# A change to a kernel

A Trainium2 kernel in raw Bass. Each change is traced through the code before it is run; then its result is given, and at the end why.

## The inputs

From the reference program:

~~~python
kernel_name = 'mk_gnn_ffn_d2_gnn_r8_8d4dd6'
~~~

The reference program's inputs, by name, type and shape:

~~~text
x: float32 [6250, 256]
src: int32 [206250]
dst: int32 [206250]
edge_attr_3: float32 [206250, 3]
L0_gnn_W: float32 [256, 256]
L0_gnn_a_src: float32 [8, 32]
L0_gnn_a_dst: float32 [8, 32]
L0_gnn_edge_W: float32 [256, 3]
L0_gnn_edge_b: float32 [256]
L0_gnn_bias: float32 [256]
L0_ffn_Wr: float32 [256, 8]
L0_ffn_br: float32 [8]
L0_ffn_ln_g: float32 [8, 256]
L0_ffn_ln_b: float32 [8, 256]
L0_ffn_W1: float32 [8, 256, 1024]
L0_ffn_b1: float32 [8, 1024]
L0_ffn_W2: float32 [8, 1024, 256]
L0_ffn_b2: float32 [8, 256]
L1_gnn_W: float32 [256, 256]
L1_gnn_attn_l: float32 [1, 8, 32]
L1_gnn_attn_r: float32 [1, 8, 32]
L1_gnn_bias: float32 [256]
L1_ffn_gate_w: float32 [256, 8]
L1_ffn_gate_b: float32 [8]
L1_ffn_w1: float32 [8, 256, 1024]
L1_ffn_b1: float32 [8, 1024]
L1_ffn_w2: float32 [8, 1024, 256]
L1_ffn_b2: float32 [8, 256]
~~~

## The kernel

This version passes the check below. Parts that the changes do not touch are left out, as marked.

~~~python
from contextlib import ExitStack
import numpy as np
import concourse.bass as bass
from concourse import mybir
F32 = mybir.dt.float32
BF16 = mybir.dt.bfloat16
I32 = mybir.dt.int32
I16 = mybir.dt.int16
ALU = mybir.AluOpType
ACT = mybir.ActivationFunctionType
AX_X = mybir.AxisListType.X
P = 128
N, D, E = 6250, 256, 206250
HEADS, DH = 8, 32
NT = -(-N // P)
NP = NT * P
ROW = D + HEADS
PROJ = D + 2 * HEADS
G = 512
CH = G // P
NG = -(-E // G)
GT = -(-NG // P)
E_FULL = (NG - 1) * G
E_LAST = E - E_FULL
W = GT * P
WIN = 32
K3 = 3 * WIN
SB = 13
COLS = SB * HEADS
MAXSLOT = NG + (N - 1) // WIN
ST = 5
TL = ST * P
MAXSTEP = -(-(MAXSLOT - 3 * SB) // (2 * SB))
RING = 5
KEEP = 3
REC = 3 * G + 1
PARTS = 12
NB = 2 * MAXSTEP + 4
LINE = 16
LINKS = 2 * SB + 2
PAD_DST = 100000
PAD16 = 30000
MASKED = -1.0e30
EPS = 1e-5
assert MAXSLOT <= (2 * MAXSTEP + 3) * SB and NB * SB <= TL and KEEP * 4 == SB - 1 and PARTS * 8 == K3
def semaphores(nc, ctx, prefix):
    taken = []
    def retire():
        nc.clear_and_free_semaphores(taken)
        nc.all_engine_barrier()
    def sem(name):
        taken.append(nc.alloc_semaphore(prefix + name))
        return taken[-1]
    ctx.callback(retire)
    return sem
def hold(eng, sem, value, passed):
    eng.wait_ge(sem, value)
    eng.sem_inc(passed, 1)
def plan_phase(nc, io, dr):
    with ExitStack() as ctx:
        sb = lambda n, s, d: ctx.enter_context(nc.sbuf_tensor("pl_" + n, s, d))
        ps = lambda n, s: ctx.enter_context(nc.psum_tensor("pl_" + n, s, F32))
        sem = semaphores(nc, ctx, "pl_")
        FULL = GT - 1
        LEFT = NG - FULL * P
# ... lines 66 to 98 left out
        N_STORES = 8 + 2 + GT + GT + 2 * ST + 6
        block = ctx.enter_context(nc.Block())
        @block.gpsimd
        def _(pool):
            nc.gpsimd.memset(one[:, :], 1.0).then_inc(s_const, 1)
            nc.gpsimd.iota(giota[:, :], pattern=[[1, W]], base=0, channel_multiplier=0,
                           allow_small_or_imprecise_dtypes=True).then_inc(s_const, 1)
            nc.gpsimd.iota(sid[:, :], pattern=[[P, ST]], base=0, channel_multiplier=1,
                           allow_small_or_imprecise_dtypes=True).then_inc(s_const, 1)
            nc.gpsimd.memset(zero[:, :], 0.0).then_inc(s_z, 1)
            nc.gpsimd.memset(zbf[:, :], 0.0).then_inc(s_z, 1)
# ... lines 110 to 122 left out
        def _(sp):
# ... lines 124 to 138 left out
            for t in range(GT):
                n = P if t < FULL else LEFT
                sp.dma_start(dr["grp"][t * P:t * P + n, :, 1, :],
                             d16[0:n, t, :].unsqueeze(1).to_broadcast([n, PARTS, G])).then_inc(s_st, 16)
            for c in range(ST):
                sp.wait_ge(s_es, c + 1)
# ... lines 145 to 157 left out
        def _(act):
# ... lines 159 to 165 left out
            for j in range(7):
                act.dma_start(dr["agg"][j * 7 * P:(j + 1) * 7 * P, :].rearrange("(p j) d -> p (j d)", p=P), zero[:, :]).then_inc(s_st, 16)
            act.dma_start(dr["agg"][NP:NP + WIN, :], zero[0:WIN, 0:ROW]).then_inc(s_st, 16)
            act.dma_start(dr["hp"][NP:NP + WIN, :, :].rearrange("n c d -> n (c d)"), zbf[:, :]).then_inc(s_st, 16)
            act.dma_start(dr["a2p"][NP:NP + WIN, :, :].rearrange("n c d -> n (c d)"), zbf[:, 0:3 * HEADS]).then_inc(s_st, 16)
            act.dma_start(dr["nsf"][0:1].rearrange("(a b) -> a b", a=1), zero[0:1, 0:1]).then_inc(s_st, 16)
            act.wait_ge(s_attr, 16 * (FULL + 2))
            for t in range(GT):
                nc.scalar.copy(part[:, t, 0:3, :], attr[:, t, :, :].rearrange("p e c -> p c e")).then_inc(s_hi, 1)
            act.wait_ge(s_ones, 2)
            for t in range(GT):
                act.wait_ge(s_res, t + 1)
                nc.scalar.copy(part[:, t, 4:7, :], attr[:, t, :, :].rearrange("p e c -> p c e")).then_inc(s_mid, 1)
            for t in range(GT):
                n = P if t < FULL else LEFT
# ... lines 181 to 183 left out
        def _(pe):
            pe.wait_ge(s_const, 3)
            pe.wait_ge(s_row, 1)
            for n in range(5):
                mm = nc.tensor.matmul(ps_b[:, n, :], one[0:1, :], grow[0:1, n, :], start=True, stop=True)
            mm.then_inc(s_bc, 1)
        @block.vector
        def _(v):
            steps = [0]
            def done(ins):
                steps[0] += 1
                ins.then_inc(s_chain, 1)
                v.wait_ge(s_chain, steps[0])
            def tt(o, a, b, op):
                done(nc.vector.tensor_tensor(o, a, b, op))
            def ts(o, a, s1, s2, *ops):
                done(nc.vector.tensor_scalar(o, a, s1, s2, *ops))
            def whole(o, i, m, a):
                ts(o, i, m, a, ALU.mult, ALU.add)
                ts(o, o, 12582912.0, None, ALU.add)
                ts(o, o, -12582912.0, None, ALU.add)
# ... lines 205 to 210 left out
            FIRST, LAST, CUM, EXCL, LIN, LNK = 1, 5, 0, 2, 3, 4
# ... lines 212 to 250 left out
            def leftovers(t):
                v.wait_ge(s_hi, t + 1)
                seen = attr[:, t, :, :].rearrange("p e c -> p c e")
                nc.vector.tensor_tensor(seen, seen, part[:, t, 0:3, :], ALU.subtract).then_inc(s_res, 1)
            v.wait_ge(s_in, 32)
            nc.vector.tensor_scalar(d16[:, :, :], dst_i[:, :, :], float(PAD16), None, ALU.min).then_inc(s_d16, 1)
# ... lines 257 to 269 left out
def node_phase(nc, io, dr, layer):
    first = layer == 0
    with ExitStack() as ctx:
        sb = lambda n, s, d: ctx.enter_context(nc.sbuf_tensor(f"n{layer}_" + n, s, d))
        ps = lambda n, s: ctx.enter_context(nc.psum_tensor(f"n{layer}_" + n, s, F32))
        sem = semaphores(nc, ctx, f"n{layer}_")
        U = 7
# ... lines 277 to 301 left out
        ps_w = ps("ps_w", [P, 2, 512])
# ... lines 303 to 313 left out
        def _(sp):
# ... lines 315 to 328 left out
            for t in range(NT):
                k = t % U
                sp.wait_ge(s_row, t + 1)
                sp.dma_start(dr["table"][t * P:(t + 1) * P, :], row[:, k, 0:ROW]).then_inc(s_st[k], 16)
                if first:
                    sp.wait_ge(s_p2, t + 1)
# ... lines 335 to 374 left out
            def turn(t):
                pe.wait_ge(s_xg, t + 1)
                if t >= 2:
                    pe.wait_ge(s_xts, t - 1)
                for c in range(2):
                    mm = nc.tensor.transpose(ps_x[:, t % 2, c * P:(c + 1) * P], xg[:, t % U, c * P:(c + 1) * P], ident[:, :])
                mm.then_inc(s_xt, 1)
            def project(t):
                pe.wait_ge(s_xts, t + 1)
                if t >= 2:
                    pe.wait_ge(s_row, t - 1)
                for c in range(2):
                    mm = nc.tensor.matmul(ps_h[:, t % 2, 0:PROJ], xt[:, t % U, c, :], w[:, c, :], start=(c == 0), stop=(c == 1))
                mm.then_inc(s_h, 1)
# ... lines 389 to 396 left out
        def _(act):
            act.wait_ge(s_wt, 1)
            if first:
                nc.scalar.copy(w[:, :, 0:D], ps_x[:, 0:2, 0:D]).then_inc(s_wtr, 1)
            else:
                nc.scalar.copy(w_tr[:, :, :], ps_x[:, 0:2, 0:D]).then_inc(s_wtr, 1)
                nc.scalar.copy(w[:, :, 0:D], w_in[:, :, :]).then_inc(s_wtr, 1)
            act.wait_ge(s_wa, 1)
            nc.scalar.copy(w[:, :, D:PROJ], ps_w[:, :, 0:2 * HEADS]).then_inc(s_wtr, 1)
            act.wait_ge(s_wtr, 2 if first else 3)
            act.sem_inc(s_wrdy, 1)
            act.wait_ge(s_var, 1)
            nc.scalar.activation(std[:, :], var[:, :], ACT.Sqrt, bias=eps[:, 0:1]).then_inc(s_std, 1)
            def copy_x(t):
                act.wait_ge(s_xt, t + 1)
                nc.scalar.copy(xt[:, t % U, :, :], ps_x[:, t % 2, 0:D].rearrange("p (c n) -> p c n", c=2)).then_inc(s_xts, 1)
            def copy_h(t):
                k = t % U
                act.wait_ge(s_h, t + 1)
                if t >= U:
                    act.wait_ge(s_st[k], n_st * (t // U))
                    act.wait_ge(s_r1 if first else s_a2, t - U + 1)
                if first:
                    nc.scalar.copy(halves(hp[:, k, 0, :]), heads(ps_h[:, t % 2, 0:D])).then_inc(s_p0, 1)
                nc.scalar.copy(row[:, k, :], ps_h[:, t % 2, 0:PROJ]).then_inc(s_row, 1)
            copy_x(0)
            copy_x(1)
# ... lines 424 to 428 left out
        def _(v):
            steps = [0]
            def done(ins):
                steps[0] += 1
                ins.then_inc(s_chain, 1)
                v.wait_ge(s_chain, steps[0])
# ... lines 435 to 457 left out
            def normalise(t):
                if t >= U:
                    v.wait_ge(s_xt, t - U + 1)
                nc.vector.tensor_scalar(xg[:, t % U, :], xs[:, t, :], mean[:, t:t + 1], rstd[:, t:t + 1],
                                        ALU.subtract, ALU.mult).then_inc(s_xg, 1)
            def parts(t):
                k = t % U
                v.wait_ge(s_row, t + 1)
                v.wait_ge(s_p0, t + 1)
                if t >= U:
                    v.wait_ge(s_p2, t - U + 1)
                nc.vector.tensor_tensor(halves(hr[:, k, :]), heads(row[:, k, 0:D]), halves(hp[:, k, 0, :]), ALU.subtract).then_inc(s_r1, 1)
                v.wait_ge(s_r1, t + 1)
                nc.vector.tensor_copy(hp[:, k, 1, :], hr[:, k, :]).then_inc(s_p1, 1)
            def logits(t):
                v.wait_ge(s_row, t + 1)
                nc.vector.tensor_copy(a2f[:, t, :], row[:, t % U, ROW:PROJ]).then_inc(s_a2, 1)
            for t in range(3):
                normalise(t)
# ... lines 477 to 486 left out
                v.wait_ge(s_a2s, 1)
                done(nc.vector.tensor_tensor(a2r[:, :, :], a2f[:, :, :], a2p[:, :, 0, :], ALU.subtract))
                nc.vector.tensor_copy(a2p[:, :, 1, :], a2r[:, :, :]).then_inc(s_a2s, 1)
                v.wait_ge(s_a2s, 2)
                nc.vector.tensor_tensor(a2p[:, :, 2, :], a2r[:, :, :], a2p[:, :, 1, :], ALU.subtract).then_inc(s_a2s, 1)
def edge_phase(nc, io, dr, layer):
    first = layer == 0
    with ExitStack() as ctx:
        sb = lambda n, s, d: ctx.enter_context(nc.sbuf_tensor(f"e{layer}_" + n, s, d))
        ps = lambda n, s: ctx.enter_context(nc.psum_tensor(f"e{layer}_" + n, s, F32))
        sem = semaphores(nc, ctx, f"e{layer}_")
        OHW = SB * CH * WIN
        SELW = SB * WIN
        WIDE = 2 * COLS - HEADS
        PAD_M = P - WIN
        ident = sb("ident", [P, P], F32)
        one = sb("one", [1, P], F32)
        nbi = sb("nbi", [1, 4], I32)
        nods = sb("nods", [1, NB, LINE], I32)
        q3 = sb("q3", [P, 1], F32)
        miota = sb("miota", [P, WIN], F32)
        pm = sb("pm", [P, WIN], F32)
        eidx = sb("eidx", [P, 2, SB, 2 * CH], I32)
        ns = sb("ns", [P, 2, SB + 1], F32)
        nid = sb("nid", [K3, 2, SB], F32)
        dn = sb("dn", [P, SB, CH], F32)
        dd = sb("dd", [P, SB], F32)
        oh = sb("oh", [P, 2, OHW + PAD_M], F32)
        sel = sb("sel", [P, 2, SELW + PAD_M], F32)
        ohT = sb("ohT", [K3, 2, G], BF16)
        rows = sb("rows", [P, 2, SB, CH, ROW], F32)
# ... lines 518 to 532 left out
        res = sb("res", [P, KEEP + 1, ROW], F32)
# ... lines 534 to 536 left out
        if first:
            hp = sb("hp", [K3, RING, D], BF16)
            w_st = sb("w_st", [4, D], F32)
            w_rest = sb("w_rest", [4, D], F32)
            w_part = sb("w_part", [4, 3, D], BF16)
            w_enc = sb("w_enc", [K3, D], BF16)
            adst = sb("adst", [P, 2], F32)
            hmask = sb("hmask", [P, 2, HEADS], F32)
            hwide = sb("hwide", [P, 2, WIDE], F32)
            encr = sb("encr", [P, 2, G], F32)
            u = sb("u", [P, 2, 2, G], F32)
            lk, fmax, near = sb("lk", [COLS, G], F32), sb("fmax", [COLS, G], F32), mx
            nodes, lags = miota, pm
            ps_enc = ps("ps_enc", [P, 512])
            ps_hd = ps("ps_hd", [P, 2, 512])
        else:
            aw = sb("aw", [K3, RING, WIDE], BF16)
            ps_k, ps_f, ps_i = ps("ps_k", [P, 512]), ps("ps_f", [P, 512]), ps("ps_i", [P, 512])
            lk, fmax, near = ps_k[0:COLS, :], ps_f[0:COLS, :], ps_f[0:COLS, :]
            nodes, lags = ps_i[:, 0:WIN], ps_i[:, WIN:2 * WIN]
        ps_X = ps("ps_X", [P, 512])
        ps_o = ps("ps_o", [P, 512])
        ps_w = ps("ps_w", [P, 2, CH, P])
        ps_s = ps("ps_s", [P, 512])
        s_nb, s_const, s_w, s_wp, s_we, s_init, s_ready = (sem(n) for n in ("nb", "const", "w", "wp", "we", "init", "ready"))
        s_ld = [sem(f"ld{r}") for r in range(RING)]
        s_ei, s_ns, s_fr, s_rows = ([sem(f"{n}{k}") for k in range(2)] for n in ("ei", "ns", "fr", "rows"))
        s_nid, s_dn, s_oht, s_enc, s_hd, s_relu, s_u, s_us, s_xa = (sem(n) for n in ("nid", "dn", "oht", "enc", "hd", "relu", "u", "us", "xa"))
        s_X, s_y, s_lk, s_f, s_b, s_turn, s_q, s_f8, s_mr, s_mc, s_al, s_d, s_col, s_phi, s_phb, s_cf, s_m = (
            sem(n) for n in ("X", "y", "lk", "f", "b", "turn", "q", "f8", "mr", "mc", "al", "d", "col", "phi", "phb", "cf", "m"))
        s_z, s_exp, s_wt, s_wc, s_sc, s_cs, s_o, s_ev, s_out = (sem(n) for n in ("z", "exp", "wt", "wc", "sc", "cs", "o", "ev", "out"))
        s_pv, s_pp, s_pa, s_ps, s_pg = (sem(n) for n in ("pv", "pp", "pa", "ps", "pg"))
        N_LD = 32
        N_TAB = 48
        N_ROWS = 16 * SB * CH
        EV0, O0 = 10, SB
        CF, PH = 2 * COLS, 2 * COLS + 2
        PER = 2 if first else 1
        row_of = lambda tile: tile[0:1, :].rearrange("a (h x) -> a h x", h=HEADS)
        def ring(s):
            return s % 4 if s < 12 else 4
        def loads_of(b, s):
            return b * (3 * N_LD) + (s // 4 + 1) * N_LD if s < 12 else b * N_LD + N_LD
        def kept(s):
            return s % KEEP if s < SB - 1 else KEEP
        def behind(s):
            return 5 if s < 4 else 4 if s < 12 else SB
        def steps_of(eng):
            eng.wait_ge(s_nb, N_TAB)
            return eng.value_load(nbi[0:1, 0:1], min_val=1, max_val=MAXSTEP)
        def numbers(eng, table, b, top):
            why = "the planning stage writes only groups and starts of windows that lie inside their arrays"
            _, vals = nc.values_load_multi_w_load_instructions(table[0:1, bass.ds(b, 1), 0:SB].rearrange("a b s -> a (b s)"),
                                                               engines=[eng.engine], min_val=0, max_val=top,
                                                               skip_runtime_bounds_check_because=why)
            return [nc.s_assert_within(x, 0, top, skip_runtime_bounds_check_because=why) for x in vals]
        block = ctx.enter_context(nc.Block())
        @block.sync
        def _(sp):
# ... lines 596 to 609 left out
            def tables(t, k):
                with nc.allow_non_contiguous_dma(reason="an edge's numbers go to the partition that its row goes to"):
                    sp.dma_start(eidx[:, k, :, :], dr["eslot"][bass.ds(t, SB), :, :].rearrange("t p c -> p t c")).then_inc(s_ei[k], 16)
                sp.dma_start(ns[:, k, :], dr["nsf"][bass.ds(t, SB + 1)].partition_broadcast(P)).then_inc(s_ns[k], 16)
            def flags(t, k):
                sp.dma_start(fr[:, k, :], dr["rec"][bass.ds(t, SB), :].unsqueeze(1).to_broadcast([SB, HEADS, REC])).then_inc(s_fr[k], 16)
                sp.dma_start(link[0:1, k, 0:HEADS * LINKS].rearrange("a (h x) -> a h x", h=HEADS)[:, :, 1:LINKS - 1],
                             dr["flg"][bass.ds(t, SB), :].rearrange("(a t) c -> a (t c)", a=1).unsqueeze(1).to_broadcast([1, HEADS, 2 * SB])
                             ).then_inc(s_fr[k], 16)
            def load(r, g, n):
                if first:
                    sp.dma_start(at[:, r, :, :].rearrange("q c e -> q (c e)"),
                                 dr["grp"][bass.ds(g, 1), :, :, :].rearrange("a m c e -> a m (c e)").to_broadcast([K3 // PARTS, PARTS, 2 * G])
                                 ).then_inc(s_ld[r], 16)
                    sp.dma_start(hp[:, r, :], dr["hp"][bass.ds(n, WIN), :, :].rearrange("n p d -> (n p) d")).then_inc(s_ld[r], 16)
                else:
                    sp.dma_start(at[:, r, 1, :], dr["grp"][bass.ds(g, 1), 0, 1, :].to_broadcast([K3, G])).then_inc(s_ld[r], 16)
                    with nc.allow_non_contiguous_dma(reason="eight logits of a node's three parts"):
                        sp.dma_start(aw[:, r, COLS - HEADS:COLS], dr["a2p"][bass.ds(n, WIN), :, :].rearrange("n p d -> (n p) d")).then_inc(s_ld[r], 16)
            sp.wait_ge(s_ready, 1)
            for b in range(2):
# ... lines 631 to 649 left out
            def phase(b, k):
                n = b + 2
                groups, starts = numbers(sp, grps, n, NG - 1), numbers(sp, nods, n, NP)
                for s in range(SB):
                    t = b * SB + (2 * SB + s)
                    hold(sp, s_hd if first else s_xa, t * PER - (behind(s) - 1) * PER, s_ps)
                    load(ring(s), groups[s], starts[s])
                    if s == 2:
                        hold(sp, s_z, b + 1, s_ps)
                        flags(b * SB + 2 * SB, k)
                    if s == 6:
                        hold(sp, s_lk, b + 2, s_ps)
                        hold(sp, s_dn, b * 2 + 4, s_ps)
                        tables(b * SB + 3 * SB, 1 - k)
# ... lines 664 to 670 left out
        def _(pool):
# ... lines 672 to 676 left out
            nc.gpsimd.iota(miota[:, :], pattern=[[1, WIN]], base=0, channel_multiplier=0,
                           allow_small_or_imprecise_dtypes=True).then_inc(s_const, 1)
            nc.gpsimd.iota(pm[:, :], pattern=[[-1, WIN]], base=0, channel_multiplier=1,
                           allow_small_or_imprecise_dtypes=True).then_inc(s_const, 1)
            nc.gpsimd.iota(q3[:, :], pattern=[[0, 1]], base=0, channel_multiplier=1,
                           allow_small_or_imprecise_dtypes=True).then_inc(s_const, 1)
            if first:
                nc.gpsimd.memset(hmask[:, :, :], 1.0).then_inc(s_const, 1)
# ... lines 685 to 690 left out
            def gather(k, s):
                for j in range(CH):
                    pool.indirect_dma_start(rows[:, k, s, j, :], None, dr["table"][:, :],
                                            bass.IndirectOffsetOnAxis(eidx[:, k, s, j:j + 1], 0)).then_inc(s_rows[k], 16)
# ... lines 695 to 699 left out
            def phase(b, k, turn):
                hold(pool, s_ei[k], turn * 16 + 16, s_pg)
                for s in range(SB):
                    hold(pool, s_o, b * SB + (O0 + s + 1), s_pg)
                    gather(k, s)
# ... lines 705 to 709 left out
        def _(pe):
# ... lines 711 to 715 left out
            def enc(b, s, h):
# ... lines 717 to 724 left out
                nc.tensor.matmul(ps_enc[:, :], w_enc[:, h * P:(h + 1) * P], at[:, ring(s), 0, :].bitcast(BF16),
                                 start=True, stop=True).then_inc(s_enc, 1)
                nc.tensor.matmul(ps_hd[:, h, :], hp[:, ring(s), h * P:(h + 1) * P], ohT[:, par(s), :],
                                 start=True, stop=True).then_inc(s_hd, 1)
            def free_scores(b):
                if not (isinstance(b, int) and b == 0):
                    hold(pe, s_lk, b, s_pp)
            def score(b, s):
                hold(pe, s_us, b * SB + (s + 1), s_pp)
                nc.tensor.matmul(ps_X[0:COLS, :], hwide[:, 0, COLS - HEADS * (s + 1):2 * COLS - HEADS * (s + 1)], u[:, par(s), 0, :],
                                 start=(s == 0), stop=False, skip_group_check=True).then_inc(s_xa, 1)
            def score_owner(b, s):
                hold(pe, s_oht, b * SB + (s + 1), s_pp)
                nc.tensor.matmul(ps_X[0:COLS, :], aw[:, ring(s), COLS - HEADS * (s + 1):2 * COLS - HEADS * (s + 1)], ohT[:, par(s), :],
                                 start=(s == 0), stop=False, skip_group_check=True).then_inc(s_xa, 1)
            def products(b):
                for s in range(SB):
# ... lines 742 to 756 left out
            def logits(b):
                hold(pe, s_al, b + 1, s_pp)
                for j in range(CH):
                    mm = nc.tensor.matmul(ps_X[0:COLS, j * P:(j + 1) * P], alog[:, j, :], ident[:, :],
                                          start=False, stop=True, skip_group_check=True)
                mm.then_inc(s_X, 1)
            def turned(b):
                hold(pe, s_b, b + 1, s_pp)
                nc.tensor.transpose(ps_s[0:1, 0:COLS], bmax[:, 0:1], ident[0:COLS, 0:COLS])
                nc.tensor.transpose(ps_s[0:1, COLS:2 * COLS], bmax[:, G - 1:G], ident[0:COLS, 0:COLS]).then_inc(s_turn, 1)
            def columns(b):
                hold(pe, s_mc, b + 1, s_pp)
                for n in range(2):
                    nc.tensor.matmul(ps_s[0:COLS, CF + n:CF + n + 1], mcol[0:1, n, :], one[0:1, 0:1], start=True, stop=True)
                hold(pe, s_phi, b + 1, s_pp)
                nc.tensor.matmul(ps_s[:, PH:PH + HEADS], one[0:1, :], phi[0:1, :], start=True, stop=True).then_inc(s_col, 1)
            def weights(b, k):
                hold(pe, s_exp, b + 1, s_pp)
                for j in range(CH):
                    mm = nc.tensor.transpose(ps_w[:, k, j, 0:COLS], wT[:, j * P:(j + 1) * P], ident[0:COLS, 0:COLS])
                mm.then_inc(s_wt, 1)
            def total(b, k, s):
                t = b * SB + s
                hold(pe, s_sc, t + 1, s_pp)
                hold(pe, s_ev, t + EV0, s_pp)
                for j in range(CH):
                    at_j = (s * CH + j) * WIN
                    nc.tensor.matmul(ps_o[:, 0:ROW], oh[:, k, at_j:at_j + P], rows[:, k, s, j, :], start=(j == 0), stop=False)
                if s == 0:
                    hold(pe, s_cs, b * 2 + 2, s_pp)
                seen = cs[:, :] if s == 0 else res[:, kept(s - 1), :]
                nc.tensor.matmul(ps_o[:, 0:ROW], sel[:, k, s * WIN:s * WIN + P], seen, start=False, stop=True).then_inc(s_o, 1)
            def phase(b, k, pre, turn):
                m, n = b + 1, b + 2
                for s in range(SB):
                    total(b, k, s)
                    if pre and s == 2:
                        free_scores(n)
                    if first and pre:
                        for h in range(2):
                            enc(n, s, h)
                            if h == 0 and s >= 2:
                                score(n, s - 2)
                    if turn and s == 1:
                        logits(m)
                    if not first and pre and s >= 2:
                        score_owner(n, s - 2)
                    if turn and s == 4:
                        turned(m)
                    if turn and s == 7:
                        columns(m)
                    if turn and s == 10:
                        weights(m, 1 - k)
                if pre:
                    for s in range(SB - 2, SB):
                        if first:
                            score(n, s)
                        else:
                            score_owner(n, s)
# ... lines 816 to 833 left out
        def _(act):
            act.wait_ge(s_ready, 1)
            act.sem_inc(s_ev, EV0)
            def relu(b, s):
                t = b * SB + s
                for h in range(2):
                    hold(act, s_enc, t * 2 + (h + 1), s_pa)
                    nc.scalar.activation(encr[:, h, :], ps_enc[:, :], ACT.Relu).then_inc(s_relu, 1)
            def sources(b, k, turn):
                hold(act, s_rows[k], turn * N_ROWS + N_ROWS, s_pa)
                nc.scalar.copy(alog[:, :, :].rearrange("p j (s h) -> p s j h", h=HEADS), rows[:, k, :, :, D:ROW]).then_inc(s_al, 1)
            def leak(b):
                hold(act, s_X, b + 1, s_pa)
                nc.scalar.activation(y[:, :], ps_X[0:COLS, :], ACT.Copy, scale=0.2).then_inc(s_y, 1)
            def fade(b):
                hold(act, s_d, b + 1, s_pa)
                nc.scalar.activation(phi[0:1, :], dphi[0:1, :], ACT.Exp).then_inc(s_phi, 1)
            def power(b):
                hold(act, s_z, b + 1, s_pa)
                nc.scalar.activation(wT[:, :], z[:, :], ACT.Exp).then_inc(s_exp, 1)
            def place(b, k):
                hold(act, s_wt, b + 1, s_pa)
                nc.scalar.copy(rows[:, k, :, :, D:ROW], ps_w[:, k, :, 0:COLS].rearrange("p j (s h) -> p s j h", h=HEADS)).then_inc(s_wc, 1)
            def evict(b, s):
                hold(act, s_o, b * SB + (s + 1 + O0), s_pa)
                nc.scalar.copy(res[0:WIN, kept(s), :], ps_o[0:WIN, 0:ROW]).then_inc(s_ev, 1)
            def store(b, s, start):
                t = b * SB + s
                hold(act, s_ev, t + (1 + EV0), s_pa)
                if not isinstance(t, int) or t > 0:
                    hold(act, s_out, t * 16, s_pa)
                act.dma_start(dr["agg"][bass.ds(start, WIN), :], res[0:WIN, kept(s), :]).then_inc(s_out, 16)
            def phase(b, k, pre, turn, turns):
                m, n = b + 1, b + 2
                starts = numbers(act, nods, b, NP)
                for s in range(SB):
                    evict(b, s)
                    if first and pre:
                        relu(n, s)
                    store(b, s, starts[s])
                    if turn and s == 1:
                        sources(m, 1 - k, turns)
                        leak(m)
                    if turn and s == 6:
                        fade(m)
                    if turn and s == 9:
                        power(m)
                    if turn and s == 10:
                        place(m, 1 - k)
# ... lines 883 to 902 left out
        def _(v):
            steps = [0]
            def done(ins):
                steps[0] += 1
                ins.then_inc(s_init, 1)
                v.wait_ge(s_init, steps[0])
# ... lines 909 to 921 left out
                done(nc.vector.memset(hwide[:, :, :], 0.0))
                done(nc.vector.memset(w_enc[:, :], 0.0))
                done(nc.vector.tensor_copy(hwide[:, :, COLS - HEADS:COLS], hmask[:, :, :]))
                v.sem_inc(s_ready, 1)
                v.wait_ge(s_w, 16 * (8 + HEADS))
                done(nc.vector.tensor_copy(w_part[:, 0, :], w_st[:, :]))
                done(nc.vector.tensor_tensor(w_rest[:, :], w_st[:, :], w_part[:, 0, :], ALU.subtract))
                done(nc.vector.tensor_copy(w_part[:, 1, :], w_rest[:, :]))
                done(nc.vector.tensor_tensor(w_rest[:, :], w_rest[:, :], w_part[:, 1, :], ALU.subtract))
                nc.vector.tensor_copy(w_part[:, 2, :], w_rest[:, :]).then_inc(s_wp, 1)
            else:
                done(nc.vector.memset(aw[:, :, :], 0.0))
                done(nc.vector.tensor_copy(nodes, miota[:, :]))
                done(nc.vector.tensor_copy(lags, pm[:, :]))
                v.sem_inc(s_ready, 1)
            def node_ids(b, k, turn):
                hold(v, s_ns[k], turn * 16 + 16, s_pv)
                nc.vector.tensor_scalar(nid[:, k, :], ns[0:K3, k, 1:SB + 1], q3[0:K3, 0:1], None, ALU.add).then_inc(s_nid, 1)
                hold(v, s_nid, b + 1, s_pv)
            def owners(b, k, s, p):
                t = b * SB + s
                hold(v, s_ld[ring(s)], loads_of(b, s), s_pv)
                if not isinstance(t, int) or t >= 2:
                    hold(v, s_hd if first else s_xa, t * PER - PER, s_pv)
                nc.vector.tensor_scalar(ohT[:, p, :], at[:, ring(s), 1, :], nid[:, k, s:s + 1], None, ALU.is_equal).then_inc(s_oht, 1)
            def products(b, s, p):
                t = b * SB + s
                for h in range(2):
                    hold(v, s_relu, t * 2 + (h + 1), s_pv)
                    hold(v, s_hd, t * 2 + (h + 1), s_pv)
                    if h == 0 and (not isinstance(t, int) or t >= 2):
                        hold(v, s_xa, t - 1, s_pv)
                    nc.vector.scalar_tensor_tensor(u[:, p, h, :], encr[:, h, :], adst[:, h:h + 1], ps_hd[:, h, :],
                                                   ALU.add, ALU.mult).then_inc(s_u, 1)
                hold(v, s_u, t * 2 + 2, s_pv)
                nc.vector.tensor_tensor(u[:, p, 0, :], u[:, p, 0, :], u[:, p, 1, :], ALU.add).then_inc(s_us, 1)
            def distances(b, k, turn):
                hold(v, s_ei[k], turn * 16 + 16, s_pv)
                hold(v, s_ns[k], turn * 16 + 16, s_pv)
                nc.vector.tensor_tensor(dn[:, :, :], eidx[:, k, :, CH:2 * CH], ns[:, k, 1:SB + 1].unsqueeze(2).to_broadcast([P, SB, CH]),
                                        ALU.subtract).then_inc(s_dn, 1)
                nc.vector.tensor_tensor(dd[:, :], ns[:, k, 1:SB + 1], ns[:, k, 0:SB], ALU.subtract).then_inc(s_dn, 1)
            def one_hots(b, k):
                hold(v, s_dn, b * 2 + 2, s_pv)
                nc.vector.tensor_tensor(oh[:, k, 0:OHW].rearrange("p (x m) -> p x m", m=WIN),
                                        dn[:, :, :].rearrange("p s j -> p (s j)").unsqueeze(2).to_broadcast([P, SB * CH, WIN]),
                                        nodes[:, :].unsqueeze(1).to_broadcast([P, SB * CH, WIN]), ALU.is_equal)
                nc.vector.tensor_tensor(sel[:, k, 0:SELW].rearrange("p (x m) -> p x m", m=WIN),
                                        dd[:, :].unsqueeze(2).to_broadcast([P, SB, WIN]),
                                        lags[:, :].unsqueeze(1).to_broadcast([P, SB, WIN]), ALU.is_equal)
            def largest(b):
                hold(v, s_y, b + 1, s_pv)
                nc.vector.tensor_tensor(lk[:, :], ps_X[0:COLS, :], y[:, :], ALU.max).then_inc(s_lk, 1)
            def runs_forth(b, k, turn):
                hold(v, s_fr[k], turn * 32 + 32, s_pv)
                hold(v, s_lk, b + 1, s_pv)
                nc.vector.tensor_tensor_scan(fmax[:, :], fr[:, k, 0:G], lk[:, :], 0.0, ALU.add, ALU.max).then_inc(s_f, 1)
            def runs_back(b, k):
                hold(v, s_f, b + 1, s_pv)
                nc.vector.tensor_tensor_scan(bmax[:, ::-1], fr[:, k, G:0:-1], fmax[:, ::-1], 0.0, ALU.add, ALU.max).then_inc(s_b, 1)
            def chain(b, k):
                nc.vector.tensor_copy(row_of(qrow)[:, :, 0], row_of(mrow)[:, :, LINKS - 2]).then_inc(s_q, 1)
                hold(v, s_turn, b + 1, s_pv)
                nc.vector.tensor_copy(row_of(qrow)[:, :, 1:LINKS - 1].rearrange("a h (s n) -> a n s h", n=2),
                                      ps_s[0:1, 0:2 * COLS].rearrange("a (n s h) -> a n s h", n=2, h=HEADS)).then_inc(s_q, 1)
                hold(v, s_q, b * 2 + 2, s_pv)
                nc.vector.tensor_tensor_scan(frow[0:1, :], link[0:1, k, 0:HEADS * LINKS], qrow[0:1, :], 0.0, ALU.add, ALU.max).then_inc(s_f8, 1)
# ... lines 989 to 995 left out
            def peaks(b, k):
                hold(v, s_col, b + 1, s_pv)
                nc.vector.tensor_copy(cf[:, :], ps_s[0:COLS, CF:CF + 2]).then_inc(s_cf, 1)
                hold(v, s_cf, b + 1, s_pv)
                nc.vector.scalar_tensor_tensor(near[:, :], fr[:, k, G + 1:2 * G + 1], cf[:, 0:1], bmax[:, :], ALU.add, ALU.max).then_inc(s_m, 1)
                hold(v, s_m, b * 2 + 1, s_pv)
                nc.vector.scalar_tensor_tensor(mx[:, :], fr[:, k, 2 * G + 1:REC], cf[:, 1:2], near[:, :], ALU.add, ALU.max).then_inc(s_m, 1)
                hold(v, s_m, b * 2 + 2, s_pv)
                nc.vector.tensor_tensor(z[:, :], lk[:, :], mx[:, :], ALU.subtract).then_inc(s_z, 1)
            def carried(b):
                hold(v, s_ev, b * SB + EV0, s_pv)
                last = kept(SB - 1)
                nc.vector.tensor_tensor(cs[0:WIN, 0:D].rearrange("p (h c) -> p h c", h=HEADS), res[0:WIN, last, 0:D].rearrange("p (h c) -> p h c", h=HEADS),
                                        ps_s[0:WIN, PH:PH + HEADS].unsqueeze(2).to_broadcast([WIN, HEADS, DH]), ALU.mult).then_inc(s_cs, 1)
                nc.vector.tensor_tensor(cs[0:WIN, D:ROW], res[0:WIN, last, D:ROW], ps_s[0:WIN, PH:PH + HEADS], ALU.mult).then_inc(s_cs, 1)
            def scaled(b, k, s):
                if s == 0:
                    hold(v, s_wc, b + 1, s_pv)
                part = rows[:, k, s, :, 0:D].rearrange("p j (h c) -> p j h c", h=HEADS)
                nc.vector.tensor_tensor(part, part, ps_w[:, k, :, s * HEADS:(s + 1) * HEADS].unsqueeze(3).to_broadcast([P, CH, HEADS, DH]), ALU.mult).then_inc(s_sc, 1)
            ahead = 1 if first else 0
            def phase(b, k, pre, turn, turns, next_turns):
                m, n = b + 1, b + 2
                if pre:
                    node_ids(n, k, next_turns)
                if first and pre:
                    owners(n, k, 0, par(0))
                carried(b)
                for s in range(SB):
                    if s + 2 < SB:
                        scaled(b, k, s + 2)
                    elif turn:
                        scaled(m, 1 - k, s + 2 - SB)
                    if pre and s + ahead < SB:
                        owners(n, k, s + ahead, par(s + ahead))
                    if first and pre:
                        products(n, s, par(s))
                    if turn and s == 0:
                        distances(m, 1 - k, turns)
                    if turn and s == 1:
                        largest(m)
                    if turn and s == 2:
                        runs_forth(m, 1 - k, turns)
                    if turn and s == 3:
                        runs_back(m, 1 - k)
                    if turn and s == 5:
                        chain(m, 1 - k)
                    if turn and s == 8:
                        peaks(m, 1 - k)
                    if turn and s == 9:
                        one_hots(m, 1 - k)
# ... lines 1047 to 1079 left out
TB = 256
SUB = TB // P
EXP, FF = 8, 1024
FC = FF // P
DC = D // P
CAP = -(-(5 * N) // (4 * EXP))
R = 7
XW = D + 2
FMAX = 3.4028234e38
def max_blocks(top):
    return (top * N + EXP * (TB - 1)) // TB
def ffn_phases(nc, io, dr, layer, src, rows_in, out):
    first = layer == 0
# ... lines 1093 to 1100 left out
    with ExitStack() as outer:
        keep = lambda n, s, d: outer.enter_context(nc.sbuf_tensor(f"f{layer}_" + n, s, d))
        tab_i = keep("tab_i", [1, n_tab], I32)
        cnt_i = keep("cnt_i", [1, 4], I32)
        with ExitStack() as ctx:
            sb = lambda n, s, d: ctx.enter_context(nc.sbuf_tensor(f"r{layer}_" + n, s, d))
            ps = lambda n, s: ctx.enter_context(nc.psum_tensor(f"r{layer}_" + n, s, F32))
# ... lines 1108 to 1128 left out
            oh = sb("oh", [P, 2, NT, EXP], F32)
# ... lines 1130 to 1149 left out
            s_kept, s_w1 = sem("kept"), sem("w1")
# ... lines 1151 to 1155 left out
                def keep_rows(c):
                    sp.dma_start(rows_in[c * R * P:(c + 1) * R * P, :].rearrange("(t p) d -> p t d", p=P),
                                 xs[:, c * R:(c + 1) * R, :]).then_inc(s_kept, 16)
# ... lines 1159 to 1186 left out
            def _(pool):
# ... lines 1188 to 1195 left out
                nc.gpsimd.iota(iota8[:, :], pattern=[[1, EXP]], base=0, channel_multiplier=0,
                               allow_small_or_imprecise_dtypes=True).then_inc(s_const, 1)
                nc.gpsimd.iota(iotan[:, :], pattern=[[P, NT]], base=0, channel_multiplier=1,
                               allow_small_or_imprecise_dtypes=True).then_inc(s_const, 1)
                nc.gpsimd.iota(blkrow[:, :], pattern=[[1, n_tab]], base=0, channel_multiplier=0,
                               allow_small_or_imprecise_dtypes=True).then_inc(s_const, 1)
                pool.wait_ge(s_in, 1)
                pool.wait_ge(s_slot, 1)
# ... lines 1204 to 1217 left out
            def _(pe):
                pe.wait_ge(s_const, 8)
                pe.wait_ge(s_w, 48)
                def turn(i, k):
                    hold(pe, s_xg, i * R + (k + 1), s_pp)
                    hold(pe, s_xT, i * R + (k + 1), s_pp)
                    for c in range(DC):
                        mm = nc.tensor.transpose(ps_x[:, pslot(k), c * P:(c + 1) * P], xg[:, k, c * P:(c + 1) * P], ident[:, :])
                    mm.then_inc(s_t, 1)
                def logits(i, k):
                    hold(pe, s_xT, i * R + (k + 3), s_pp)
                    for c in range(DC):
                        mm = nc.tensor.matmul(ps_l[:, bass.ds(i * R + k, 1), :], xT[:, k, c, :], wr[:, c, :], start=(c == 0), stop=(c == DC - 1))
                    mm.then_inc(s_l, 1)
# ... lines 1232 to 1240 left out
                nc.tensor.matmul(ps_c[:, 0, 0:NT * EXP], upper[:, :], picks, start=True, stop=True)
                nc.tensor.matmul(ps_c[:, 1, 0:NT * EXP], allone[:, :], picks, start=True, stop=True).then_inc(s_cnt, 1)
            @block.scalar
            def _(act):
# ... lines 1245 to 1250 left out
                with act.Fori(0, NT // R) as i:
                    for k in range(R):
                        hold(act, s_t, i * R + (k + R + 1), s_pa)
                        nc.scalar.copy(xT[:, k, :, :], ps_x[:, pslot(k), 0:D].rearrange("p (c n) -> p c n", c=DC)).then_inc(s_xT, 1)
                act.wait_ge(s_soft, 1)
                nc.scalar.activation(pr[:, :, :], tmp[:, :, :], ACT.Exp).then_inc(s_exp, 1)
# ... lines 1257 to 1259 left out
                def done(ins):
                    steps[0] += 1
                    ins.then_inc(s_chain, 1)
                    v.wait_ge(s_chain, steps[0])
                def tt(o, a, b, op):
                    done(nc.vector.tensor_tensor(o, a, b, op))
                def ts(o, a, s1, s2, *ops):
                    done(nc.vector.tensor_scalar(o, a, s1, s2, *ops))
# ... lines 1268 to 1288 left out
                def stats(t0, count):
                    v.wait_ge(s_stat, count)
                    m, var, d = lnv[:, 0, :], lnv[:, 1, :], lnv[:, 2, :]
                    tt(m, st[:, :, 1], st[:, :, 4], ALU.add)
                    ts(m, m, 0.5, None, ALU.mult)
                    tt(d, st[:, :, 1], st[:, :, 4], ALU.subtract)
                    done(nc.vector.scalar_tensor_tensor(d, d, 0.25, d, ALU.mult, ALU.mult))
                    tt(var, st[:, :, 2], st[:, :, 5], ALU.add)
                    done(nc.vector.scalar_tensor_tensor(var, var, 1.0 / D, d, ALU.mult, ALU.add))
                    v.sem_inc(s_var, 1)
                    v.wait_ge(s_std, t0)
                    done(nc.vector.reciprocal(lnv[:, 4, :], lnv[:, 3, :]))
# ... lines 1301 to 1329 left out
                def red(o, i, op):
                    done(nc.vector.tensor_reduce(o, i, AX_X, op))
# ... lines 1332 to 1402 left out
        with ExitStack() as ctx:
            sb = lambda n, s, d: ctx.enter_context(nc.sbuf_tensor(f"x{layer}_" + n, s, d))
            ps = lambda n, s: ctx.enter_context(nc.psum_tensor(f"x{layer}_" + n, s, F32))
# ... lines 1406 to 1440 left out
                def load(b, k):
                    e = sp.value_load(tab_i[0:1, bass.ds(b, 1)], min_val=0, max_val=EXP - 1)
                    one = lambda name: io[name][bass.ds(e, 1)]
                    sp.dma_start(xin[:, k, :, :], xb[bass.ds(b * TB, TB), :].rearrange("(s p) d -> p s d", p=P)).then_inc(s_ldx[k], 16)
                    if first:
                        sp.dma_start(lng[:, k, :], one("L0_ffn_ln_g").rearrange("a (p c) -> (a p) c", c=DC)).then_inc(s_ldx[k], 16)
                        sp.dma_start(lnb[:, k, :], one("L0_ffn_ln_b").rearrange("a (p c) -> (a p) c", c=DC)).then_inc(s_ldx[k], 16)
                    sp.dma_start(w1[:, k, :, :], one(names["w1"]).rearrange("a (p c) f -> (a p) c f", c=DC)).then_inc(s_ldw[k], 16)
                    sp.dma_start(w2[:, k, :, :], one(names["w2"]).rearrange("a (p j) d -> (a p) j d", j=FC)).then_inc(s_ldw[k], 16)
                    sp.dma_start(b1[:, k, :], one(names["b1"]).rearrange("a (p j) -> (a p) j", j=FC)).then_inc(s_ldw[k], 16)
                    sp.dma_start(b2[:, k, :], one(names["b2"]).rearrange("a d -> (a d)").partition_broadcast(P)).then_inc(s_ldw[k], 16)
# ... lines 1452 to 1462 left out
            def _(pool):
# ... lines 1464 to 1467 left out
                nc.gpsimd.iota(spare[:, :], pattern=[[P, SUB]], base=NP + 1, channel_multiplier=1,
                               allow_small_or_imprecise_dtypes=True).then_inc(s_const, 1)
                pool.sem_inc(s_free, 2)
                pairs = pool.value_load(cnt_i[0:1, 0:1], min_val=1, max_val=(nblk_max + 1) // 2)
# ... lines 1472 to 1491 left out
                def turn(k):
                    for c in range(DC):
                        for s in range(SUB):
                            mm = nc.tensor.transpose(ps_x[:, c, s * P:(s + 1) * P],
                                                     xin[:, k, s, 0:D].rearrange("p (m c) -> p c m", c=DC)[:, c, :], ident[:, :])
                    mm.then_inc(s_t, 1)
# ... lines 1498 to 1521 left out
            def _(act):
                act.sem_inc(s_act, 4)
                pairs = act.value_load(cnt_i[0:1, 0:1], min_val=1, max_val=(nblk_max + 1) // 2)
                with act.Fori(0, pairs) as i:
                    for k in range(2):
                        for j in range(FC):
                            hold(act, s_h, i * (2 * FC) + (k * FC + j + 1), s_pa)
                            nc.scalar.activation(hT[:, k, j, :], ps_h[:, j % 4, 0:TB], ACT.Gelu if first else ACT.Relu,
                                                 bias=b1[:, k, j:j + 1]).then_inc(s_act, 1)
            @block.vector
            def _(v):
                def affine(k):
                    for c in range(DC):
                        if first:
                            ins = nc.vector.tensor_scalar(xT[:, k, c, :], ps_x[:, c, :], lng[:, k, c:c + 1], lnb[:, k, c:c + 1],
                                                          ALU.mult, ALU.add)
                        else:
                            ins = nc.vector.tensor_copy(xT[:, k, c, :], ps_x[:, c, :])
                    ins.then_inc(s_xT, 1)
                def rows_of(k, noted):
                    nc.vector.scalar_tensor_tensor(idf[:, 0, :], xin[:, k, :, D], 0.0, spare[:, :], ALU.is_equal, ALU.mult).then_inc(s_ix, 1)
                    hold(v, s_ix, noted + 1, s_pv)
                    nc.vector.scalar_tensor_tensor(idf[:, 1, :], xin[:, k, :, D], -1.0, idf[:, 0, :], ALU.add, ALU.add).then_inc(s_ix, 1)
                    hold(v, s_ix, noted + 2, s_pv)
                    nc.vector.tensor_copy(wt[:, k, :], xin[:, k, :, D + 1]).then_inc(s_ix, 1)
                    nc.vector.tensor_copy(idx[:, k, :], idf[:, 1, :]).then_inc(s_ix, 1)
# ... lines 1548 to 1589 left out
def scratch(nc):
    dr = {}
    for name, shape, dt in (("dsp", [NG, 2, G], I32), ("grp", [NG, PARTS, 2, G], I16), ("eslot", [TL, P, 2 * CH], I32),
                            ("rec", [TL, REC], BF16), ("grps", [TL], I32), ("nods", [TL], I32), ("nsf", [1 + TL], F32),
                            ("flg", [TL, 2], F32), ("nblk", [1, 4], I32),
                            ("table", [NP, ROW], F32), ("hp", [NP + WIN, 3, D], BF16), ("a2p", [NP + WIN, 3, HEADS], BF16),
                            ("agg", [NP + WIN, ROW], F32), ("x2", [NP + TB, D], F32), ("x3", [NP + TB, D], F32),
                            ("xb", [(max_blocks(2) + 4) * TB + 2 * P, XW], F32)):
        dr[name] = nc.dram_tensor("sc_" + name, shape, dt).ap()
    return dr
def build(nc, io, out):
    dr = scratch(nc)
    plan_phase(nc, io, dr)
    node_phase(nc, io, dr, 0)
    edge_phase(nc, io, dr, 0)
    ffn_phases(nc, io, dr, 0, io["x"], dr["x2"], dr["x2"])
    node_phase(nc, io, dr, 1)
    edge_phase(nc, io, dr, 1)
    ffn_phases(nc, io, dr, 1, dr["x2"], dr["x3"], out)
_INS = ["x", "src", "dst", "edge_attr_3", "L0_gnn_W", "L0_gnn_a_src", "L0_gnn_a_dst", "L0_gnn_edge_W", "L0_gnn_edge_b",
# ... lines 1610 to 1612 left out
def kernel(**inputs):
# ... lines 1614 to 1617 left out
    for name in _INS:
        a = np.ascontiguousarray(inputs[name])
        arrays[f"in_{name}_dram"] = a
        io[name] = nc.dram_tensor(f"in_{name}_dram", a.shape, mybir.dt.from_np(a.dtype), kind="ExternalInput").ap()
    out = nc.dram_tensor("out_0_dram", (N, D), F32, kind="ExternalOutput").ap()
# ... lines 1623 to 1626 left out
~~~

## The check

Each version is built for the chip and then run in the instruction-level simulator with its race detector on. The run must end, and the outputs must be finite and agree with the reference within bounds. A version can fail by a data race, a semaphore race, a deadlock, NaN or inf, wrong values, a read of memory that it has not written, or a refusal by the build. The simulator fills memory that was never written with NaN and refuses most reads of bytes that still belong to an earlier tile.

## Change 1, to the kernel above

~~~diff
--- before.py
+++ after.py
@@ -499,6 +499,7 @@
         SELW = SB * WIN
         WIDE = 2 * COLS - HEADS
         PAD_M = P - WIN
+        CF, PH = 2 * COLS, 2 * COLS + 8
         ident = sb("ident", [P, P], F32)
         one = sb("one", [1, P], F32)
         nbi = sb("nbi", [1, 4], I32)
@@ -558,6 +559,7 @@
         ps_o = ps("ps_o", [P, 512])
         ps_w = ps("ps_w", [P, 2, CH, P])
         ps_s = ps("ps_s", [P, 512])
+        place_of = (ps_o[:, 0:ROW], ps_s[:, PH + HEADS:PH + HEADS + ROW])
         s_nb, s_const, s_w, s_wp, s_we, s_init, s_ready = (sem(n) for n in ("nb", "const", "w", "wp", "we", "init", "ready"))
         s_ld = [sem(f"ld{r}") for r in range(RING)]
         s_ei, s_ns, s_fr, s_rows = ([sem(f"{n}{k}") for k in range(2)] for n in ("ei", "ns", "fr", "rows"))
@@ -570,7 +572,6 @@
         N_TAB = 48
         N_ROWS = 16 * SB * CH
         EV0, O0 = 10, SB
-        CF, PH = 2 * COLS, 2 * COLS + 2
         PER = 2 if first else 1
         row_of = lambda tile: tile[0:1, :].rearrange("a (h x) -> a h x", h=HEADS)
         def ring(s):
@@ -777,15 +778,18 @@
                 mm.then_inc(s_wt, 1)
             def total(b, k, s):
                 t = b * SB + s
+                sums = place_of[(k + s) % 2]
                 hold(pe, s_sc, t + 1, s_pp)
-                hold(pe, s_ev, t + EV0, s_pp)
+                hold(pe, s_ev, t + (EV0 - 1), s_pp)
                 for j in range(CH):
                     at_j = (s * CH + j) * WIN
-                    nc.tensor.matmul(ps_o[:, 0:ROW], oh[:, k, at_j:at_j + P], rows[:, k, s, j, :], start=(j == 0), stop=False)
+                    nc.tensor.matmul(sums, oh[:, k, at_j:at_j + P], rows[:, k, s, j, :], start=(j == 0), stop=False)
                 if s == 0:
                     hold(pe, s_cs, b * 2 + 2, s_pp)
+                else:
+                    hold(pe, s_ev, t + EV0, s_pp)
                 seen = cs[:, :] if s == 0 else res[:, kept(s - 1), :]
-                nc.tensor.matmul(ps_o[:, 0:ROW], sel[:, k, s * WIN:s * WIN + P], seen, start=False, stop=True).then_inc(s_o, 1)
+                nc.tensor.matmul(sums, sel[:, k, s * WIN:s * WIN + P], seen, start=False, stop=True).then_inc(s_o, 1)
             def phase(b, k, pre, turn):
                 m, n = b + 1, b + 2
                 for s in range(SB):
@@ -854,9 +858,9 @@
             def place(b, k):
                 hold(act, s_wt, b + 1, s_pa)
                 nc.scalar.copy(rows[:, k, :, :, D:ROW], ps_w[:, k, :, 0:COLS].rearrange("p j (s h) -> p s j h", h=HEADS)).then_inc(s_wc, 1)
-            def evict(b, s):
+            def evict(b, k, s):
                 hold(act, s_o, b * SB + (s + 1 + O0), s_pa)
-                nc.scalar.copy(res[0:WIN, kept(s), :], ps_o[0:WIN, 0:ROW]).then_inc(s_ev, 1)
+                nc.scalar.copy(res[0:WIN, kept(s), :], place_of[(k + s) % 2][0:WIN, :]).then_inc(s_ev, 1)
             def store(b, s, start):
                 t = b * SB + s
                 hold(act, s_ev, t + (1 + EV0), s_pa)
@@ -867,7 +871,7 @@
                 m, n = b + 1, b + 2
                 starts = numbers(act, nods, b, NP)
                 for s in range(SB):
-                    evict(b, s)
+                    evict(b, k, s)
                     if first and pre:
                         relu(n, s)
                     store(b, s, starts[s])
~~~

### Trace

1. The hunks in order.
- Hunk 1 moves `CF, PH` to the top of `edge_phase` and changes PH from `2 * COLS + 2` to `2 * COLS + 8` (columns of `ps_s`).
- Hunk 2 adds `place_of`, a pair of PSUM views: one in `ps_o`, one in `ps_s` from column `PH + HEADS`.
- Hunk 3 deletes the old `CF, PH` line.
- Hunk 4 (PE `total`) picks `sums = place_of[(k + s) % 2]`, lowers the opening wait on `s_ev` by one, and for s > 0 adds `hold(pe, s_ev, t + EV0, s_pp)` before the last matmul.
- Hunks 5 and 6 (ACT) give `evict` the argument `k` and make it read the same view.

2. Shapes. COLS = 13 * 8 = 104, so CF = 208 and PH = 216, and `place_of[1]` covers columns 224 to 487 (ROW = 264). The bank has 512 fp32 columns. `columns` writes 208, 209 and 216 to 223; `turned` writes 0 to 207. No column is shared, and every matmul output stays in one bank. `CF`, `PH`, `ps_o` and `ps_s` are all defined before `place_of` uses them.

3. Parity. Does the alternation survive a block boundary? SB = 13 is odd. With the block's buffer index k alternating with b, the last total of block 0 (k=0, s=12) uses place 0, and the first of block 1 (k=1, s=0) uses place 1. PE and ACT use the same formula. The views alternate correctly.

4. Reuse of a view. `act.sem_inc(s_ev, EV0)` starts the count at 10, and evict(t) raises it to t + 11. Total t waits for t + 9, which evict(t-2) gives: that was the last user of the same view. For t = 0 the wait is 9 and the starting increment of 10 meets it; for t = 5 it is 14, given by evict(3). The view's own columns are safe.

5. The read of `res`. For s > 0, `hold(pe, s_ev, t + EV0, s_pp)` means evict(t-1) finished, so `res[:, kept(s - 1), :]` is ready. For s = 0, `seen` is `cs`, and `hold(pe, s_cs, b * 2 + 2, s_pp)` covers it. Evict(t) overwrites the slot of t-3, whose reader was total(t-2); evict(t) waits for `s_o` of total t. That order holds. The DMA of t-3 is covered by store(t-1), which waited for `s_out` at (t-1)*16 before evict(t) on the ACT queue.

6. Deadlock. Besides `s_sc`, the first matmuls need only an older eviction, and the later hold needs evict(t-1), which waits on `s_o` of total t-1, earlier on PE. No new cycle appears in the printed waits.

7. Accumulation bits. Now `ps_s` holds an accumulation group. `columns` uses `start=True`, which clears the whole bank's bits over the quadrants written. Does one fall inside a group? `phase` calls `total(b, k, s)` to its `stop=True` before `turned(m)` or `columns(m)`, and matmuls run in program order. In the other direction, a total's `start=(j == 0)` clears bits but not data, so the results of `turned` and `columns` stay readable. The sums are not damaged this way.

8. Bank sharing. The Trainium skill's PSUM page says that two different engines touching the same bank and 32-partition quadrant at once collide, even at disjoint columns, and that ordering has to be by bank and quadrant. Totals write all 128 partitions (lhsT has P columns), so all four quadrants of the `ps_s` bank. Each other user of `ps_s` must therefore be ordered with each odd-place total and its eviction.

9. `chain` against totals, block 0, k = 0, with `turn` set. PE runs `turned(1)` after total(4), then total(5), which has (0 + 5) % 2 = 1 and writes `ps_s`. The vector read is `ps_s[0:1, 0:2 * COLS]` after `hold(v, s_turn, b + 1, s_pv)`. What holds total(5) until that read ends? It waits for `s_sc` at 6 and `s_ev` at 14, then 15. `scaled(b, k, 5)` is issued in vector iteration s = 3; `chain(m, 1 - k)` comes in iteration s = 5. The evictions are on ACT and wait on `s_o`; evicts 3 and 4 precede `fade(m)` on ACT. So neither wait implies that the copy is done. Once `turned(1)` is complete, PE can write the bank with total(5) while VectorE reads quadrant 0 of it. Nothing orders these two. Part of `chain` is left out, but the reading line and its wait are printed.

10. `columns` against evictions, same block. Total(7) uses place 1, so evict(7) reads `ps_s[0:32, 224:488]` on ACT. PE follows total(7) with `columns(1)`, which waits on `s_mc` and `s_phi`. `fade(m)` is issued at ACT iteration s = 6, before evict(7), and `s_mc` stems from the vector side. Neither waits for evict(7). The matmuls at CF and PH write quadrant 0 while ACT may read it. This is a second unordered pair.

11. The other parity, k = 1. Total(4) uses place 1, so evict(4) reads `ps_s` while `turned(m)`, which waits only for `s_b`, may write it. Total(8) also uses place 1: its waits are `s_sc` for `scaled` 8 (vector iteration 6) and the evictions, while `peaks` reads `ps_s[0:COLS, CF:CF + 2]` in vector iteration 8. That is unordered too.

12. `carried` for k = 1. It reads `ps_s[0:WIN, PH:PH + HEADS]` after `s_ev` reaches b*13 + 10. Total(b, 1, 0) starts its four matmuls into `ps_s` after `s_ev` reaches b*13 + 9 and `s_sc` reaches b*13 + 1, and only its fifth matmul waits for `s_cs`. `scaled(m, ..., 0)` is issued in the previous block's iteration 11, ahead of `carried`. Here again the bank is written beside a vector read.

13. Did the earlier form contain this? There `ps_s` saw only `turned`, `columns`, `chain`, `peaks` and `carried`, and all totals went to `ps_o`. `turned` and its read in `chain` are tied by `s_turn`; `columns` and the read in `peaks` by `s_col`. The hazard comes from placing totals in that bank.

14. Weighing. Column ranges, parity, view reuse, `res` reads and accumulation all hold, so values in a lucky timing would be right, and neither a hang nor a refused operand shows. The missing order is by bank: total(5) against `chain`, `columns` against evict(7), `turned` against evict(4), total(8) against `peaks`, total(0) against `carried`. These recur in every pair of blocks that runs with `turn`, and a race detector that counts bank conflicts should meet one early in layer 0. The forecast is a PSUM bank conflict on `ps_s`.

Verdict before the run: it fails with a data race (chance of passing: 7 in 100).

### Result

The version failed with a data race.

~~~text
PsumBankConflict: PSUM bank conflict (core 0): PE WRITE(e0_ps_s) and the earlier DVE READ(e0_ps_s) both use PSUM bank 7, partitions 0-31, and nothing orders them: the earlier instruction is DVE instruction #491 and engine PE is only synchronized with DVE instructions through #488.
Prior Instruction I-9456 : DVE TensorCopy out=[dt.float32@e0_qrow_set+1:[[224, 1], [1, 2], [2, 13], [28, 8]]] in=[dt.float32@e0_ps_s_set:[[512, 1], [1, 208]]]  update:S[e0_q]++1
Current Instruction I-4982 :  PE Matmult out=[dt.float32@e0_ps_s_set+224:[[512, 128], [1, 264]]] in=[dt.float32@e0_rows_set+7392:[[27456, 128], [1, 264]], dt.float32@e0_oh_set+896:[[3520, 128], [1, 128]]] start_tensor_calc=True stop_tensor_calc=False tile_size=(128, 128) tile_position=(0, 0) 
~~~

## Trying a fix

Step 9 names the `chain` read of `e0_ps_s`, 208 columns, against a place-1 total. Offsets 7392 = 28 * 264 and 896 = 28 * 32 make the PE write total(7), not total(5). Repair: fixed parity, with `turned`, `columns`, `chain`, `peaks` and `carried` each ordered against totals and evictions.

~~~diff
--- before.py
+++ after.py
@@ -779,7 +779,7 @@
             def total(b, k, s):
                 t = b * SB + s
-                sums = place_of[(k + s) % 2]
+                sums = place_of[s % 2]
                 hold(pe, s_sc, t + 1, s_pp)
-                hold(pe, s_ev, t + (EV0 - 1), s_pp)
+                hold(pe, s_ev, t + (EV0 if s == 0 else EV0 - 1), s_pp)
                 for j in range(CH):
                     at_j = (s * CH + j) * WIN
@@ -794,4 +794,8 @@
                 m, n = b + 1, b + 2
                 for s in range(SB):
+                    if turn and s == 7:
+                        hold(pe, s_q, b * 2 + 4, s_pp)
+                    if turn and s == 9:
+                        hold(pe, s_cf, b + 2, s_pp)
                     total(b, k, s)
                     if pre and s == 2:
@@ -806,7 +810,7 @@
                     if not first and pre and s >= 2:
                         score_owner(n, s - 2)
-                    if turn and s == 4:
+                    if turn and s == 6:
                         turned(m)
-                    if turn and s == 7:
+                    if turn and s == 8:
                         columns(m)
                     if turn and s == 10:
@@ -861,5 +865,5 @@
             def evict(b, k, s):
                 hold(act, s_o, b * SB + (s + 1 + O0), s_pa)
-                nc.scalar.copy(res[0:WIN, kept(s), :], place_of[(k + s) % 2][0:WIN, :]).then_inc(s_ev, 1)
+                nc.scalar.copy(res[0:WIN, kept(s), :], place_of[s % 2][0:WIN, :]).then_inc(s_ev, 1)
             def store(b, s, start):
                 t = b * SB + s
~~~

Odd totals alone use `ps_s`. Totals 6 and 8 wait for evictions 5 and 7 before `turned` and `columns`; totals 7 and 9 wait for both DVE reads; `s_cs` covers `carried`. Two places stay in use, except across a block boundary. The new risk is deadlock: the printed waits close no cycle, since `chain` needs only `owners` and `products` already issued. Left-out waits in `enc` remain a smaller risk. Passing is likely. Chance of passing: 80 in 100.

The patched version passed the check.

The run confirms the patch in the simulator; it was not run on a chip. It cures the fault: both places stay in use, and the waits order the `ps_s` users. No hunk was tested alone. It gives up the overlap of total(0) with eviction 12 and delays `turned` and `columns`. "`chain` needs only `owners` and `products`" is false: it also waits on `s_turn`, which follows total(6).

## Why change 1 failed

The deciding rule, from the message and the Trainium skill's PSUM page, is that two engines may not touch one bank and quadrant unordered. `scaled` for s = 7 is issued before `chain` in vector iteration 5, so `s_sc` does not cover the copy. Before the change every total went to `ps_o`. A chip would be harmed when the two overlap, with `PSUM_COLLISION` and wrong data.

The trace in hindsight. The forecast was right. Step 8 decided it, with order kept by bank rather than by column.

Step 9, "Nothing orders these two", is false of total(5) while `pre` holds. In layer 0, before `chain`, `products(n, 5)` waits for `relu(n, 5)`, which ACT issues after `evict` 5 has waited for total(5). In layer 1, before `chain`, `owners(n, k, 5, ...)` waits on `s_xa` for `score_owner(n, 3)`, which PE issues after total(5).

Step 11, "unordered too", fails likewise for total(8) against `peaks`; the next odd-place total, 10, lacks that order. Step 14 repeats both pairs.

Step 5, "Evict(t) overwrites the slot of t-3", is true only for s = 3 to 11: by `kept`, the slot overwritten is that of t-4 at s = 0 to 2 and that of t-13 at s = 12, whose reader is `carried`. The order it concludes still holds, because `evict` waits for total t, which comes after those readers.

Steps 10 and 11 on evictions 7 and 4 are doubtful in layer 0, because `enc`, partly left out, may wait on `s_relu`. The failing run settles only the `chain` pair. The patched version keeps totals in `ps_s` and orders the other pairs too, so its pass does not show which of them raced.

To carry over. When a matmul output moves into spare columns of a PSUM bank that other engines read or write, check every pair by bank and 32-partition quadrant. For each pair, trace all waits ahead of it on both engines, including those of neighbouring work, to find which iteration is really unordered.
